# A change to a kernel

A Trainium2 kernel in Tile for eight cores. Each change is traced through the code before it is run; then its result is given, and at the end why.

## The reference

~~~python
import numpy as np
import jax
import jax.numpy as jnp
def _softmax(x, axis=-1):
    return jax.nn.softmax(x, axis=axis)
def _gelu(x):
    return jax.nn.gelu(x, approximate=True)
def _silu(x):
    return jax.nn.silu(x)
def _sigmoid(x):
    return jax.nn.sigmoid(x)
def _layernorm(x, axis=-1, eps=1e-05):
    m = jnp.mean(x, axis=axis, keepdims=True)
    v = jnp.var(x, axis=axis, keepdims=True)
    return (x - m) / jnp.sqrt(v + eps)
def _scatter_add(tgt, idx, src, axis=0):
    return tgt.at[idx].add(src)
def _segment_sum(src, seg, n):
    return jax.ops.segment_sum(src, seg, n)
kernel_name = 'mk_xattn_ffn_d1_seqx_r4_6b7252'
def setup_float32(seed: int=0):
    np.random.seed(seed)
    _w = jnp.asarray
    def _rec_inputs():
        import jax
        import jax.numpy as jnp
        _rk = jax.random.key(0)
        x = -0.000125 + 0.9999 * jax.random.normal(jax.random.fold_in(_rk, 1), (2, 512, 1024), jnp.float32)
        _lenS = 512 - jax.random.randint(jax.random.fold_in(_rk, 7), (2,), 0, max(1, 512 // 4) + 1, jnp.int32)
        _lenS2 = 1024 - jax.random.randint(jax.random.fold_in(_rk, 8), (2,), 0, max(1, 1024 // 4) + 1, jnp.int32)
        _ctx_4096P = jax.random.normal(jax.random.fold_in(_rk, 11), (2, 16, 1024), jnp.float32)
        _ctx_4096c = jax.random.dirichlet(jax.random.fold_in(_rk, 511), 0.3 * jnp.ones((16,), jnp.float32), (2, 1024))
        _ctx_4096t = jnp.einsum('bsk,bkd->bsd', _ctx_4096c, _ctx_4096P)
        _ctx_4096t = _ctx_4096t * jax.lax.rsqrt(jnp.mean(jnp.square(_ctx_4096t)) + 1e-12) * 0.953939
        ctx_4096 = -5.72187e-05 + 0.999849 * (_ctx_4096t + 0.3 * jax.random.normal(jax.random.fold_in(_rk, 611), (2, 1024, 1024), jnp.float32))
        return (x, ctx_4096)
    x, ctx_4096 = _rec_inputs()
    def _L0_xattn_setup():
        import jax, jax.numpy as jnp
        import numpy as np
        QMIN = 0.0
        QMAX = 255.0
        def fake_quant(x, scale, zp):
            s = scale.reshape(())
            z = zp.reshape(())
            q = jnp.clip(jnp.round(x / s + z), QMIN, QMAX)
            return (q - z) * s
        key = jax.random.key(0)
        k1, k2 = jax.random.split(key)
        B, M, K, N = (4, 512, 1024, 1024)
        x1 = jax.random.normal(k1, (B, M, K), dtype=jnp.float32)
        x2 = jax.random.normal(k2, (B, K, N), dtype=jnp.float32)
        x1_scale = jnp.full((1,), 8.0 / 255.0, dtype=jnp.float32)
        x1_zp = jnp.full((1,), 128.0, dtype=jnp.float32)
        x2_scale = jnp.full((1,), 8.0 / 255.0, dtype=jnp.float32)
        x2_zp = jnp.full((1,), 128.0, dtype=jnp.float32)
        return {'x1': x1, 'x2': x2, 'x1_scale': x1_scale, 'x1_zp': x1_zp, 'x2_scale': x2_scale, 'x2_zp': x2_zp}
    _L0_xattn_all = _L0_xattn_setup()
    _L0_xattn_in = {k: v for k, v in _L0_xattn_all.items() if k in ('x1_scale', 'x1_zp', 'x2_scale', 'x2_zp')}
    del _L0_xattn_all
    def _L0_ffn_setup():
        import jax, jax.numpy as jnp
        import numpy as np
        B, S, D_IN, D_OUT = (2, 512, 1024, 1024)
        E, K, R = (8, 2, 16)
        SCALING = 32.0 / 16.0
        key = jax.random.key(0)
        ks = jax.random.split(key, 6)
        x = jax.random.normal(ks[0], (B, S, D_IN), dtype=jnp.float32)
        gate_w = jax.random.normal(ks[1], (E, D_IN), dtype=jnp.float32) * 0.02
        base_w = jax.random.normal(ks[2], (D_OUT, D_IN), dtype=jnp.float32) * 0.02
        base_b = jax.random.normal(ks[3], (D_OUT,), dtype=jnp.float32) * 0.02
        lora_A = jax.random.normal(ks[4], (E, R, D_IN), dtype=jnp.float32) * 0.02
        lora_B = jax.random.normal(ks[5], (E, D_OUT, R), dtype=jnp.float32) * 0.02
        return {'x': x, 'gate_w': gate_w, 'base_w': base_w, 'base_b': base_b, 'lora_A': lora_A, 'lora_B': lora_B}
    _L0_ffn_all = _L0_ffn_setup()
    _L0_ffn_in = {k: v for k, v in _L0_ffn_all.items() if k in ('gate_w', 'base_w', 'base_b', 'lora_A', 'lora_B')}
    del _L0_ffn_all
    return {'x': x, 'ctx_4096': ctx_4096, 'L0_xattn_x1_scale': _L0_xattn_in['x1_scale'], 'L0_xattn_x1_zp': _L0_xattn_in['x1_zp'], 'L0_xattn_x2_scale': _L0_xattn_in['x2_scale'], 'L0_xattn_x2_zp': _L0_xattn_in['x2_zp'], 'L0_ffn_gate_w': _L0_ffn_in['gate_w'], 'L0_ffn_base_w': _L0_ffn_in['base_w'], 'L0_ffn_base_b': _L0_ffn_in['base_b'], 'L0_ffn_lora_A': _L0_ffn_in['lora_A'], 'L0_ffn_lora_B': _L0_ffn_in['lora_B']}
def reference_float32(x, ctx_4096, L0_xattn_x1_scale, L0_xattn_x1_zp, L0_xattn_x2_scale, L0_xattn_x2_zp, L0_ffn_gate_w, L0_ffn_base_w, L0_ffn_base_b, L0_ffn_lora_A, L0_ffn_lora_B):
    import jax
    import jax.numpy as jnp
    def _L0_xattn_ref(x1, x2, x1_scale, x1_zp, x2_scale, x2_zp):
        import jax, jax.numpy as jnp
        import numpy as np
        QMIN = 0.0
        QMAX = 255.0
        def fake_quant(x, scale, zp):
            s = scale.reshape(())
            z = zp.reshape(())
            q = jnp.clip(jnp.round(x / s + z), QMIN, QMAX)
            return (q - z) * s
        q1 = fake_quant(x1, x1_scale, x1_zp)
        q2 = fake_quant(x2, x2_scale, x2_zp)
        return jnp.matmul(q1, q2)
    def _L0_ffn_ref(x, gate_w, base_w, base_b, lora_A, lora_B):
        import jax, jax.numpy as jnp
        import numpy as np
        B, S, D_IN, D_OUT = (2, 512, 1024, 1024)
        E, K, R = (8, 2, 16)
        SCALING = 32.0 / 16.0
        gate_logits = jnp.einsum('bsd,ed->bse', x, gate_w)
        weights, selected = jax.lax.top_k(gate_logits, K)
        weights = jax.nn.softmax(weights.astype(jnp.float32), axis=2).astype(x.dtype)
        result = jnp.einsum('bsd,od->bso', x, base_w) + base_b
        w_full = jnp.sum(jax.nn.one_hot(selected, E, dtype=x.dtype) * weights[..., None], axis=2)
        low = jnp.einsum('bsd,erd->ebsr', x, lora_A)
        lora_out = jnp.einsum('ebsr,eor,bse->bso', low, lora_B, w_full)
        result = result + SCALING * lora_out
        return result
    x = x + _L0_xattn_ref(_layernorm(x, axis=-1), ctx_4096, L0_xattn_x1_scale, L0_xattn_x1_zp, L0_xattn_x2_scale, L0_xattn_x2_zp)
    x = x + _L0_ffn_ref(_layernorm(x, axis=-1), L0_ffn_gate_w, L0_ffn_base_w, L0_ffn_base_b, L0_ffn_lora_A, L0_ffn_lora_B)
    return x
_drawn_inputs = setup_float32
def setup_float32(seed=0):
    import zlib
    import numpy as np
    out = dict(_drawn_inputs(seed))
    spreads = {}
    factors = {'L0_ffn_gate_w': 8.0, 'L0_ffn_base_b': 64.0, 'L0_ffn_lora_A': 8.0, 'L0_ffn_lora_B': 8.0}
    for name, (base, spread) in spreads.items():
        noise = np.random.default_rng([zlib.crc32(name.encode()), seed]).standard_normal(out[name].shape)
        drawn = base * np.exp(spread * noise) if base else spread * noise
        out[name] = jnp.asarray(drawn.astype(out[name].dtype))
    for name, factor in factors.items():
        out[name] = (out[name] * factor).astype(out[name].dtype)
    return out
def setup_inputs():
    return {k: jnp.asarray(v).astype(jnp.bfloat16) for k, v in setup_float32(0).items()}
def reference(**inputs):
    out = reference_float32(**{k: v.astype(jnp.float32) for k, v in inputs.items()})
    return jax.tree.map(lambda v: v.astype(jnp.bfloat16), out)
~~~

## The kernel

This version passes the check below.

~~~python
from concourse import bass, mybir
from concourse.libnrt import PhysicalAddress, get_dma_mask_from_physical, logical_to_physical_core_id
from concourse.masks import make_identity
F32 = mybir.dt.float32
BF16 = mybir.dt.bfloat16
F16 = mybir.dt.float16
ALU = mybir.AluOpType
AF = mybir.ActivationFunctionType
ET = mybir.EngineType
P = 128
D = 1024
E = 8
R = 16
EPS = 1e-5
OFF = 1024.0
HALF = 512
Q = 256
AG = R + 1
QR = 32
def input_shard_spec():
    return {
        "x": ("core_a", ("core_b", "hbm"), None),
        "ctx_4096": ("core_a", None, None),
        "L0_ffn_lora_A": (("core_a", "core_b", "hbm"), None, None),
        "L0_ffn_gate_w": (("core_a", "core_b", "hbm"), None),
    }
def _phys(logical, arm):
    return logical_to_physical_core_id(logical % 128, arm.node_id_4, trn_type="TRN2")
def kernel(tc, ins, outs):
    nc = tc.nc
    out = outs[0][:, :, :].flatten_outer_dims()
    x = ins["x"][:, :, :].flatten_outer_dims()
    ctx = ins["ctx_4096"][:, :, :].flatten_outer_dims()
    W = ins["L0_ffn_base_w"][:, :]
    Bv = ins["L0_ffn_base_b"]
    A = ins["L0_ffn_lora_A"][:, :, :]
    LB, G = ins["L0_ffn_lora_B"][:, :, :], ins["L0_ffn_gate_w"][:, :]
    sc = [ins[f"L0_xattn_{n}"] for n in ("x1_scale", "x1_zp", "x2_scale", "x2_zp")]
    v, s, g, pe, sy = nc.vector, nc.scalar, nc.gpsimd, nc.tensor, nc.sync
    with (
        tc.sbuf_pool(name="const", bufs=1) as cp,
        tc.sbuf_pool(name="work", bufs=1) as wp,
        tc.psum_pool(name="pst", bufs=3) as pst,
        tc.psum_pool(name="psm", bufs=1) as psm,
    ):
        def col(nm, n=1, dt=F32):
            return cp.tile([P, n], dt, name=nm)
        eva = wp.tile([P, 8, 9, AG], BF16, name="eva")
        ev = [wp.tile([P, 8, 8 if q else 9, QR], BF16, name=f"ev{q}") for q in range(4)]
        res = [wp.tile([P, 8, Q], BF16, name=f"res{q}") for q in range(4)]
        mine = [wp.tile([P, Q], BF16, name=f"mine{q}") for q in range(4)]
        scal = col("scal", 4, BF16)
        idh = cp.tile([P, P], F16, name="idh")
        def load_scal(eng, i):
            eng.dma_start(scal[:, i : i + 1], sc[i][:].rearrange("(a b) -> a b", b=1).broadcast_to([P, 1]))
        with tc.manual_schedule():
            for i in (2, 3):
                load_scal(g, i)
            make_identity(nc, idh[:])
        with (
            tc.manual_schedule(),
            tc.collective(
                replica_groups=[list(range(8))],
                shared_outs=[t[:] for t in [eva] + ev + res],
                sems=15,
            ) as cc,
        ):
            nhalf = col("nhalf")
            v.memset(nhalf[:], -0.5)
            xt = wp.tile([P, D], BF16, name="xt")
            cv = ctx.rearrange("(h p j) n -> p h j n", h=2, j=4)
            ct = [wp.tile([P, 2, D], BF16, name=f"ct{c}") for c in range(4)]
            wa = wp.tile([QR + AG, D], BF16, name="wa")
            ws = wp.tile([3 * QR, D], BF16, name="ws")
            bvt = wp.tile([2, D], BF16, name="bvt")
            lbt = wp.tile([64, E, 256], BF16, name="lbt")
            def load_ctx(eng, j):
                eng.dma_start(ct[j // 2][:, j % 2], cv[:, j // 4, j % 4, :])
            sy.dma_start(xt[:, 0:HALF], x[:, 0:HALF])
            s.dma_start(xt[:, HALF:], x[:, HALF:])
            load_scal(s, 0)
            load_ctx(sy, 0)
            load_scal(s, 1)
            load_ctx(sy, 1)
            load_ctx(sy, 2)
            pid = nc.sync.partition_id()
            Wv = W.rearrange("(q r i) d -> q r i d", q=4, i=QR)
            sy.dma_start(wa[0:QR], Wv[0:1, bass.ds(pid, 1)].rearrange("q r i d -> q (r i) d"))
            load_ctx(sy, 3)
            onesm = cp.tile([P, P], BF16, name="onesm")
            v.memset(onesm[:], 1.0)
            warm = col("warm")
            s.activation(warm[:], nhalf[:], AF.Sigmoid)
            s.dma_start(wa[QR : QR + R, :], A.rearrange("e r d -> (e r) d"))
            s.dma_start(wa[QR + R :, :], G)
            for j in range(4, 8):
                load_ctx(sy, j)
            sy.dma_start(lbt[:], LB.rearrange("e (p j) r -> p e (j r)", j=16))
            sy.dma_start(ws[:], Wv[1:4, bass.ds(pid, 1)].rearrange("q r i d -> q (r i) d"))
            sy.dma_start(bvt[:], Bv[:].rearrange("(a b) -> a b", a=1).broadcast_to([2, D]))
            zt = cp.tile([P, HALF], BF16, name="zt")
            v.memset(zt[:], 0.0)
            onesc = col("onesc", 1, F16)
            v.memset(onesc[:], 1.0)
            onesr = cp.tile([2, P], BF16, name="onesr")
            v.memset(onesr[:], 1.0)
            idb = cp.tile([P, P], BF16, name="idb")
            dummy = psm.tile([P, HALF], F32, name="o1")
            def keep_warm(n):
                for _ in range(n):
                    pe.matmul(dummy[:], zt[:, 0:P], zt[:], start=True, stop=True)
            keep_warm(13)
            st1 = cp.tile([P, 2, 6], F32, name="st1")
            for h in range(2):
                v.bn_stats(st1[:, h, :], xt[:, h * HALF : (h + 1) * HALF])
            mv1 = col("mv1", 2)
            v.bn_aggr(mv1[:], st1[:])
            rstd1 = col("rstd1")
            ve1 = col("ve1")
            v.tensor_scalar(ve1[:], mv1[:, 1:2], EPS, None, op0=ALU.add)
            g.tensor_tensor(rstd1[:], ve1[:], nhalf[:], op=ALU.pow)
            v.tensor_copy(idb[:], idh[:])
            nm1 = col("nm1")
            v.tensor_scalar(nm1[:], mv1[:, 0:1], -1.0, None, op0=ALU.mult)
            rs = col("rs", 4)
            zo = col("zo", 4)
            def prep(i):
                v.reciprocal(rs[:, i : i + 1], scal[:, i : i + 1])
                v.tensor_scalar(zo[:, i + 1 : i + 2], scal[:, i + 1 : i + 2], OFF, None, op0=ALU.add)
            prep(0)
            prep(2)
            nz1 = col("nz1")
            rs1, z1o, rs2, z2o = rs[:, 0:1], zo[:, 1:2], rs[:, 2:3], zo[:, 3:4]
            q2 = [wp.tile([P, 2, D], F16, name=f"q2_{c}") for c in range(4)]
            def p1(eng, b, lo=0, hi=D):
                o_, i_ = q2[b // 2][:, b % 2, lo:hi], ct[b // 2][:, b % 2, lo:hi]
                if eng is s:
                    s.activation(o_, i_, AF.Identity, scale=rs2, bias=z2o)
                else:
                    eng.tensor_scalar(o_, i_, rs2, z2o, op0=ALU.mult, op1=ALU.add)
            y = [psm.tile([P, HALF], F32, name=f"y{h}") for h in range(2)]
            q1 = wp.tile([P, D], F16, name="q1")
            q1T = wp.tile([P, 2, 4, P], F16, name="q1T")
            def p2(b, lo=0, hi=D):
                o_ = q2[b // 2][:, b % 2, lo:hi]
                v.tensor_scalar(o_, o_, OFF, OFF + 255.0, op0=ALU.max, op1=ALU.min)
            def mm1(b, hs=(0, 1)):
                for h in hs:
                    pe.matmul(
                        y[h][:],
                        q1T[:, b // 4, b % 4, :],
                        q2[b // 2][:, b % 2, h * HALF : (h + 1) * HALF],
                        start=False,
                        stop=b == 7,
                    )
            a1 = col("a1")
            v.tensor_mul(a1[:], rstd1[:], rs1)
            nb1 = col("nb1")
            rcs = col("rcs")
            v.tensor_mul(rcs[:], rs1, rs2)
            v.tensor_scalar(nb1[:], nm1[:], a1[:], z1o, op0=ALU.mult, op1=ALU.add)
            L = cp.tile([P, P], BF16, name="L")
            v.tensor_scalar(L[:], idb[:], rcs[:], None, op0=ALU.mult)
            p1(s, 0)
            p1(g, 1)
            sha = wp.tile([P, 9, QR + AG], BF16, name="sha")
            shw = wp.tile([P, 3, 8, QR], BF16, name="shw")
            tpa = pst.tile([P, 8, QR + AG + 1], BF16, name="tp")
            for k in range(8):
                pe.transpose(tpa[:, k, 0 : QR + AG], wa[:, k * P : (k + 1) * P], idb[0 : QR + AG, 0 : QR + AG])
            smt = psm.tile([P, HALF], F32, name="sm")
            lg = smt[:, P : P + E * AG].rearrange("p (e r) -> p e r", r=AG)
            rsum = smt[:, HALF - 1 :]
            wsum = smt[:, 272 : 272 + QR + AG]
            s.copy(sha[:, 0:8], tpa[:, :, 0 : QR + AG])
            tpq = [pst.tile([P, 4, P], F16, name="tp") for _ in range(2)]
            def quant(eng, h):
                sl = slice(h * HALF, (h + 1) * HALF)
                eng.tensor_scalar(q1[:, sl], xt[:, sl], a1[:], nb1[:], op0=ALU.mult, op1=ALU.add)
            def clamp(h):
                sl = slice(h * HALF, (h + 1) * HALF)
                v.tensor_scalar(q1[:, sl], q1[:, sl], OFF, OFF + 255.0, op0=ALU.max, op1=ALU.min)
                for j in range(4):
                    pe.transpose(tpq[h][:, j, :], q1[:, bass.ds(h * HALF + j, P, step=4)], idh[:])
            quant(v, 0)
            quant(g, 1)
            nz2o = col("nz2o")
            v.tensor_scalar(nz2o[:], z2o, -1.0, None, op0=ALU.mult)
            clamp(0)
            cs = col("cs")
            v.tensor_mul(cs[:], scal[:, 0:1], scal[:, 2:3])
            mrx = col("mrx")
            v.tensor_mul(mrx[:], mv1[:, 0:1], rcs[:])
            ncz = col("ncz")
            v.tensor_mul(ncz[:], nz2o[:], cs[:])
            for h in range(2):
                sl = slice(h * HALF, (h + 1) * HALF)
                pe.matmul(y[h][:], L[:], xt[:, sl], start=True, stop=False)
            p2(0)
            for lo, hi in ((0, 1), (1, 4)):
                v.tensor_scalar(q1T[:, 0, lo:hi], tpq[0][:, lo:hi], z1o, None, op0=ALU.subtract)
            mm1(0)
            for k in range(8):
                pe.matmul(wsum, onesm[:], sha[:, k], start=k == 0, stop=k == 7)
            p1(s, 2)
            s.copy(sha[:, 8], wsum)
            p1(g, 3)
            p2(1)
            mm1(1)
            clamp(1)
            v.tensor_scalar(nz1[:], z1o, -1.0, None, op0=ALU.mult)
            p2(2)
            mm1(2)
            p2(3)
            mm1(3)
            p1(s, 4, 0, HALF)
            s.activation(q1T[:, 1], tpq[1][:], AF.Identity, bias=nz1[:])
            def share(i, dst, src):
                inc = cc.remote_dma_broadcast_einops(
                    dst, src, remote_sem=cc.sems[i], repeat="R p k q -> S p R k q"
                )
                cc.wait_inc(cc.sems[i], inc, acquire=[dst])
            share(0, eva[:], sha[:, :, QR:])
            p1(g, 4, HALF + Q, D)
            p1(g, 5, HALF, D)
            p1(g, 6, 0, HALF)
            p1(g, 7, HALF + Q, D)
            p1(v, 4, HALF, HALF + Q)
            for k in range(8):
                pe.matmul(rsum, q1T[:, k // 4, k % 4, :], onesc[:], start=k == 0, stop=k == 7)
            p1(v, 5, 0, HALF)
            p2(4)
            mm1(4)
            hib = col("hib", 1, BF16)
            s.copy(hib[:], rcs[:])
            hif = col("hif")
            s.copy(hif[:], hib[:])
            ecs = col("ecs")
            s.activation(ecs[:], rcs[:], AF.Square, scale=(EPS * D) ** 0.5)
            lof = col("lof")
            s.activation(lof[:], hif[:], AF.Identity, scale=-1.0, bias=rcs[:])
            p1(s, 7, HALF, HALF + Q)
            p2(5)
            mm1(5)
            p1(v, 6, HALF, D)
            L2 = cp.tile([P, P], BF16, name="L2")
            s.activation(L2[:], idb[:], AF.Identity, scale=lof[:])
            p2(6)
            mm1(6)
            p1(v, 7, 0, HALF)
            for h in (1, 0):
                p2(7, h * HALF, (h + 1) * HALF)
                mm1(7, (h,))
            ctr = col("ctr")
            v.tensor_scalar(ctr[:], rsum, nz2o[:], mrx[:], op0=ALU.mult, op1=ALU.subtract)
            corr = col("corr")
            v.tensor_mul(corr[:], rsum, ncz[:])
            R2 = cp.tile([2, P], BF16, name="R2")
            v.tensor_scalar(R2[:], onesr[:], lof[0:2], None, op0=ALU.mult)
            v.tensor_scalar(R2[0:1], onesr[0:1], hif[0:1], None, op0=ALU.mult)
            tpw = psm.tile([P, 8, 3, QR], BF16, name="o1")
            for k in range(8):
                pe.transpose(
                    tpw[:, k].rearrange("p c q -> p (c q)"), ws[:, k * P : (k + 1) * P], idb[0 : 3 * QR, 0 : 3 * QR]
                )
            lb2 = wp.tile([64, 16, E, R], BF16, name="lb2")
            def put_lb2(eng, lo, hi):
                (s.copy if eng is s else eng.tensor_copy)(
                    lb2[:, :, lo:hi].rearrange("p j e r -> p e j r"),
                    lbt[:, lo:hi].rearrange("p e (j r) -> p e j r", r=R),
                )
            share(1, ev[0][:], sha[:, :, 0:QR])
            put_lb2(g, 0, 8)
            xr = wp.tile([P, D], BF16, name="xr")
            ss = col("ss", 2)
            s.activation(xr[:, HALF:], y[1][:], AF.Identity, bias=ctr[:], accum_out=ss[:, 1:2])
            v.tensor_scalar(xr[:, 0:HALF], y[0][:], ctr[:], None, op0=ALU.add, op1=ALU.add, accum_out=ss[:, 0:1])
            v.tensor_copy(shw[:, 0], tpw[:, :, 0])
            share(2, ev[1][:], shw[:, 0])
            junk = wp.tile([P, D], BF16, name="junk")
            vv = col("vv", 2)
            for h in (1, 0):
                sl = slice(h * HALF, (h + 1) * HALF)
                s.activation(junk[:, sl], xr[:, sl], AF.Square, accum_out=vv[:, h : h + 1])
            xrT = wp.tile([P, 8, P], BF16, name="xrT")
            def turn(h):
                tpx = pst.tile([P, 4, P], BF16, name="tp")
                for k in range(4):
                    pe.transpose(tpx[:, k, :], xr[:, (h * 4 + k) * P : (h * 4 + k + 1) * P], idb[:])
                v.tensor_copy(xrT[:, h * 4 : h * 4 + 4], tpx[:])
            turn(1)
            nmean = col("nmean")
            v.tensor_scalar(nmean[:], ss[:, 0:1], ss[:, 1:2], -1.0 / D, op0=ALU.add, op1=ALU.mult)
            turn(0)
            dmean = cp.tile([P, P], BF16, name="dmean")
            v.tensor_scalar(dmean[:], idb[:], nmean[:], None, op0=ALU.mult)
            v.tensor_copy(shw[:, 1:], tpw[:, :, 1:].rearrange("p k c q -> p c k q"))
            m2 = col("m2")
            g.tensor_mul(m2[:], nmean[:], nmean[:])
            g.tensor_scalar(m2[:], m2[:], -1.0 * D, ecs[:], op0=ALU.mult, op1=ALU.add)
            rr = col("rr")
            vs = col("vs")
            g.tensor_add(m2[:], m2[:], vv[:, 1:2])
            g.tensor_add(vs[:], vv[:, 0:1], m2[:])
            g.tensor_tensor(rr[:], vs[:], nhalf[:], op=ALU.pow)
            rstd = col("rstd")
            g.tensor_scalar(rstd[:], rr[:], 32.0, 0.0, op0=ALU.mult, op1=ALU.add)
            def add_rest(h):
                sl = slice(h * HALF, (h + 1) * HALF)
                pe.matmul(y[h][:], L2[:], xt[:, sl], start=False, stop=True, skip_group_check=True)
                pe.matmul(y[h][:], R2[:], bvt[:, sl], start=False, stop=True, skip_group_check=True)
            add_rest(0)
            x2b = wp.tile([P, D], F32, name="x2b")
            def put_x2b(h):
                s.activation(x2b[:, h * HALF : (h + 1) * HALF], y[h][:], AF.Identity, scale=cs[:], bias=corr[:])
            put_x2b(0)
            for q in (2, 3):
                share(q + 1, ev[q][:], shw[:, q - 1])
            for i, k in enumerate((4, 5, 6, 7, 0, 1, 2, 3)):
                pe.matmul(lg, xrT[:, k, :], eva[:, :, k, :], start=i == 0, stop=False)
            pe.matmul(lg, dmean[:], eva[:, :, 8, :], start=False, stop=True)
            mbs = cp.tile([P, P], BF16, name="mbs")
            mb = psm.tile([P, P], F32, name="o1")
            pe.matmul(mb[:], onesm[:], dmean[:], start=True, stop=True)
            s.copy(mbs[:], mb[:])
            BT = wp.tile([P, D], BF16, name="BT")
            def put_BT(h):
                BTv = BT[:, h * HALF : (h + 1) * HALF].rearrange("q (p j) -> q j p", j=16)
                s.copy(BTv, tpb[:, :, h * 32 : (h + 1) * 32])
            o = [psm.tile([P, Q], F32, name=nm) for nm in ("o0", "o1", "y0", "y1")]
            xnT = wp.tile([P, 8, P], BF16, name="xnT")
            def mm2(q, ks=range(8)):
                for k in ks:
                    pe.matmul(o[q][:], (xnT if q else xrT)[:, k, :], ev[q][:, :, k, :], start=k == 0, stop=False)
                if not q and ks[-1] == 7:
                    pe.matmul(o[q][:], dmean[:], ev[q][:, :, 8, :], start=False, stop=False)
            top = col("top", 8)
            v.max(top[:], lg[:, :, R])
            dl = col("dl", E)
            v.tensor_scalar(dl[:], lg[:, :, R], top[:, 1:2], None, op0=ALU.subtract)
            z = col("z", E)
            v.scalar_tensor_tensor(z[:], lg[:, :, R], top[:, 0:1], dl[:], op0=ALU.subtract, op1=ALU.add)
            tpb = pst.tile([P, 16, 64], BF16, name="tp")
            for j in range(16):
                pe.transpose(tpb[:, j, :], lb2[:, j].rearrange("p e r -> p (e r)"), idb[0:64, 0:64])
            mm2(0, range(5))
            sg = col("sg", E)
            s.activation(sg[:], z[:], AF.Sigmoid, scale=rstd[:])
            put_BT(0)
            put_BT(1)
            wm = col("wm", E)
            v.tensor_scalar(wm[:], dl[:], 0.0, 2.0, op0=ALU.is_ge, op1=ALU.mult)
            lowm = cp.tile([P, E, R], F32, name="lowm")
            v.tensor_mul(lowm[:], lg[:, :, 0:R], wm[:].unsqueeze(2).broadcast_to([P, E, R]))
            wl = cp.tile([P, E, R], BF16, name="wl")
            v.tensor_mul(wl[:], lowm[:], sg[:].unsqueeze(2).broadcast_to([P, E, R]))
            tpl = pst.tile([P, P], BF16, name="tp")
            pe.transpose(tpl[:], wl[:].rearrange("p e r -> p (e r)"), idb[:])
            wlT = cp.tile([P, P], BF16, name="wlT")
            v.tensor_copy(wlT[:], tpl[:])
            def centre(eng, h):
                sl = slice(h * 4, h * 4 + 4)
                eng.tensor_tensor(xnT[:, sl], xrT[:, sl], mbs[:].unsqueeze(1).broadcast_to([P, 4, P]), op=ALU.add)
            centre(g, 1)
            centre(v, 0)
            def finish(q):
                cl = slice(q * Q, (q + 1) * Q)
                pe.matmul(o[q][:], wlT[:], BT[:, cl], start=False, stop=True)
                v.scalar_tensor_tensor(mine[q][:], o[q][:], rstd[:], x2b[:, cl], op0=ALU.mult, op1=ALU.add)
            mm2(0, range(5, 8))
            finish(0)
            add_rest(1)
            put_x2b(1)
            for q in (1, 2, 3):
                mm2(q)
                finish(q)
            def sem(q, r):
                if r >= 4:
                    return cc.sems[5 + q]
                if q < 2 and r == 1:
                    return cc.sems[13 + q]
                return cc.sems[9 + q]
            outv = out.rearrange("(r p) f -> p r f", p=P)
            for arm in tc.SwitchCoreId([ET.Pool, ET.SP]):
                me = arm.logical % 8
                base = arm.logical - me
                if me:
                    dst = _phys(base, arm)
                    mask = get_dma_mask_from_physical(arm.pa.phys, dst)
                    pa = PhysicalAddress.from_phys(dst)
                    for q in range(4):
                        cc.remote_dma(
                            res[q][:, me, :],
                            mine[q][:],
                            remote_sem=sem(q, me),
                            pid=pa.pnc,
                            routing_id=pa.rid,
                            dma_engine_mask=mask,
                        )
                else:
                    bits = [0] + [
                        get_dma_mask_from_physical(_phys(base + r, arm), arm.pa.phys).bit_count()
                        for r in range(1, 8)
                    ]
                    def store(eng, q, lo, hi):
                        src = res[q][:, lo:hi] if lo else mine[q][:].unsqueeze(1)
                        if lo:
                            cc.wait_inc(sem(q, lo), sum(bits[lo:hi]), acquire=[src])
                        eng.dma_start(outv[:, lo:hi, q * Q : (q + 1) * Q], src)
                    for eng, q, lo, hi in (
                        (sy, 0, 0, 1),
                        (g, 0, 1, 2),
                        (sy, 1, 0, 1),
                        (g, 1, 1, 2),
                        (sy, 2, 0, 1),
                        (sy, 0, 2, 4),
                        (sy, 0, 4, 8),
                        (sy, 3, 0, 1),
                        (sy, 1, 2, 4),
                        (sy, 1, 4, 8),
                        (sy, 2, 1, 4),
                        (sy, 2, 4, 8),
                        (sy, 3, 1, 4),
                        (sy, 3, 4, 8),
                    ):
                        store(eng, q, lo, hi)
~~~

## The check

Each version is built for the chip and then run in the instruction-level simulator with its race detector on. The run must end, and the outputs must be finite and agree with the reference within bounds. A version can fail by a data race, a semaphore race, a deadlock, NaN or inf, wrong values, a read of memory that it has not written, or a refusal by the build. The simulator fills memory that was never written with NaN and refuses most reads of bytes that still belong to an earlier tile. Tile gives a tile its slot at its first write; tiles of one tag take their slots in the order in which the code first writes them, while other ready work may be reordered; a deadlock over slots is found when the kernel is built. The race detector takes semaphore waits and drains, with what follows from them, as order. Queue order serves between TensorE's matmuls and transposes, except in the row-tile case below; on another engine it does not order a compute instruction's write after an earlier compute instruction's read, whatever the distance. It also counts as data races, when nothing orders them, two engines on one PSUM bank and 32-partition quadrant, reads included; two matmuls from different row tiles of one tiling mode into one bank and quadrant; and two Pool instructions in which different Q7 cores both read or both write the same 16 partitions, the cores being counted from each operand's start partition. A wait on an engine's compute instruction covers its earlier compute instructions. Most reads of SBUF or PSUM bytes last written under another tensor's name are refused, padding included.

## Change 1, to the kernel above

~~~diff
--- before.py
+++ after.py
@@ -72,7 +72,7 @@
             ct = [wp.tile([P, 2, D], BF16, name=f"ct{c}") for c in range(4)]
             wa = wp.tile([QR + AG, D], BF16, name="wa")
             ws = wp.tile([3 * QR, D], BF16, name="ws")
-            bvt = wp.tile([2, D], BF16, name="bvt")
+            bvt = wp.tile([P, D], BF16, name="bvt")
             lbt = wp.tile([64, E, 256], BF16, name="lbt")
             def load_ctx(eng, j):
                 eng.dma_start(ct[j // 2][:, j % 2], cv[:, j // 4, j % 4, :])
@@ -97,7 +97,10 @@
                 load_ctx(sy, j)
             sy.dma_start(lbt[:], LB.rearrange("e (p j) r -> p e (j r)", j=16))
             sy.dma_start(ws[:], Wv[1:4, bass.ds(pid, 1)].rearrange("q r i d -> q (r i) d"))
-            sy.dma_start(bvt[:], Bv[:].rearrange("(a b) -> a b", a=1).broadcast_to([2, D]))
+            sy.dma_start(bvt[0:2], Bv[:].rearrange("(a b) -> a b", a=1).broadcast_to([2, D]))
+            v.memset(bvt[:], 0.0)
+            R2 = cp.tile([P, P], BF16, name="R2")
+            v.memset(R2[:], 0.0)
             zt = cp.tile([P, HALF], BF16, name="zt")
             v.memset(zt[:], 0.0)
             onesc = col("onesc", 1, F16)
@@ -236,7 +239,7 @@
             hif = col("hif")
             s.copy(hif[:], hib[:])
             ecs = col("ecs")
-            s.activation(ecs[:], rcs[:], AF.Square, scale=(EPS * D) ** 0.5)
+            s.activation(ecs[:], rcs[:], AF.Square, scale=0.5 * EPS**0.5)
             lof = col("lof")
             s.activation(lof[:], hif[:], AF.Identity, scale=-1.0, bias=rcs[:])
             p1(s, 7, HALF, HALF + Q)
@@ -255,9 +258,7 @@
             v.tensor_scalar(ctr[:], rsum, nz2o[:], mrx[:], op0=ALU.mult, op1=ALU.subtract)
             corr = col("corr")
             v.tensor_mul(corr[:], rsum, ncz[:])
-            R2 = cp.tile([2, P], BF16, name="R2")
-            v.tensor_scalar(R2[:], onesr[:], lof[0:2], None, op0=ALU.mult)
-            v.tensor_scalar(R2[0:1], onesr[0:1], hif[0:1], None, op0=ALU.mult)
+            v.tensor_scalar(R2[0:2], onesr[:], lof[0:2], None, op0=ALU.mult)
             tpw = psm.tile([P, 8, 3, QR], BF16, name="o1")
             for k in range(8):
                 pe.transpose(
@@ -276,12 +277,14 @@
             s.activation(xr[:, HALF:], y[1][:], AF.Identity, bias=ctr[:], accum_out=ss[:, 1:2])
             v.tensor_scalar(xr[:, 0:HALF], y[0][:], ctr[:], None, op0=ALU.add, op1=ALU.add, accum_out=ss[:, 0:1])
             v.tensor_copy(shw[:, 0], tpw[:, :, 0])
+            nmean = col("nmean")
+            v.tensor_scalar(nmean[:], ss[:, 0:1], ss[:, 1:2], -1.0 / D, op0=ALU.add, op1=ALU.mult)
             share(2, ev[1][:], shw[:, 0])
             junk = wp.tile([P, D], BF16, name="junk")
             vv = col("vv", 2)
             for h in (1, 0):
                 sl = slice(h * HALF, (h + 1) * HALF)
-                s.activation(junk[:, sl], xr[:, sl], AF.Square, accum_out=vv[:, h : h + 1])
+                s.activation(junk[:, sl], xr[:, sl], AF.Square, scale=0.5 * D**-0.5, accum_out=vv[:, h : h + 1])
             xrT = wp.tile([P, 8, P], BF16, name="xrT")
             def turn(h):
                 tpx = pst.tile([P, 4, P], BF16, name="tp")
@@ -289,22 +292,21 @@
                     pe.transpose(tpx[:, k, :], xr[:, (h * 4 + k) * P : (h * 4 + k + 1) * P], idb[:])
                 v.tensor_copy(xrT[:, h * 4 : h * 4 + 4], tpx[:])
             turn(1)
-            nmean = col("nmean")
-            v.tensor_scalar(nmean[:], ss[:, 0:1], ss[:, 1:2], -1.0 / D, op0=ALU.add, op1=ALU.mult)
             turn(0)
+            v.tensor_scalar(R2[0:1], onesr[0:1], hif[0:1], None, op0=ALU.mult)
             dmean = cp.tile([P, P], BF16, name="dmean")
             v.tensor_scalar(dmean[:], idb[:], nmean[:], None, op0=ALU.mult)
             v.tensor_copy(shw[:, 1:], tpw[:, :, 1:].rearrange("p k c q -> p c k q"))
             m2 = col("m2")
             g.tensor_mul(m2[:], nmean[:], nmean[:])
-            g.tensor_scalar(m2[:], m2[:], -1.0 * D, ecs[:], op0=ALU.mult, op1=ALU.add)
-            rr = col("rr")
+            g.tensor_scalar(m2[:], m2[:], -0.25, ecs[:], op0=ALU.mult, op1=ALU.add)
+            rstd = col("rstd")
+            rstd2 = col("rstd2")
             vs = col("vs")
             g.tensor_add(m2[:], m2[:], vv[:, 1:2])
             g.tensor_add(vs[:], vv[:, 0:1], m2[:])
-            g.tensor_tensor(rr[:], vs[:], nhalf[:], op=ALU.pow)
-            rstd = col("rstd")
-            g.tensor_scalar(rstd[:], rr[:], 32.0, 0.0, op0=ALU.mult, op1=ALU.add)
+            g.tensor_tensor(rstd2[:], vs[:], nhalf[:], op=ALU.pow)
+            g.tensor_scalar(rstd[:], rstd2[:], 0.5, 0.0, op0=ALU.mult, op1=ALU.add)
             def add_rest(h):
                 sl = slice(h * HALF, (h + 1) * HALF)
                 pe.matmul(y[h][:], L2[:], xt[:, sl], start=False, stop=True, skip_group_check=True)
@@ -336,22 +338,24 @@
                     pe.matmul(o[q][:], dmean[:], ev[q][:, :, 8, :], start=False, stop=False)
             top = col("top", 8)
             v.max(top[:], lg[:, :, R])
-            dl = col("dl", E)
-            v.tensor_scalar(dl[:], lg[:, :, R], top[:, 1:2], None, op0=ALU.subtract)
-            z = col("z", E)
-            v.scalar_tensor_tensor(z[:], lg[:, :, R], top[:, 0:1], dl[:], op0=ALU.subtract, op1=ALU.add)
+            gl = col("gl", E)
+            v.tensor_copy(gl[:], lg[:, :, R])
+            nmid = col("nmid")
+            v.tensor_scalar(nmid[:], top[:, 0:1], top[:, 1:2], -0.5, op0=ALU.add, op1=ALU.mult)
+            wm = col("wm", E)
+            v.tensor_scalar(wm[:], gl[:], top[:, 1:2], 2.0, op0=ALU.is_ge, op1=ALU.mult)
+            nmr = col("nmr")
+            v.tensor_mul(nmr[:], nmid[:], rstd2[:])
+            lowm = cp.tile([P, E, R], F32, name="lowm")
+            v.tensor_mul(lowm[:], lg[:, :, 0:R], wm[:].unsqueeze(2).broadcast_to([P, E, R]))
             tpb = pst.tile([P, 16, 64], BF16, name="tp")
             for j in range(16):
                 pe.transpose(tpb[:, j, :], lb2[:, j].rearrange("p e r -> p (e r)"), idb[0:64, 0:64])
             mm2(0, range(5))
             sg = col("sg", E)
-            s.activation(sg[:], z[:], AF.Sigmoid, scale=rstd[:])
+            s.activation(sg[:], gl[:], AF.Sigmoid, scale=rstd2[:], bias=nmr[:])
             put_BT(0)
             put_BT(1)
-            wm = col("wm", E)
-            v.tensor_scalar(wm[:], dl[:], 0.0, 2.0, op0=ALU.is_ge, op1=ALU.mult)
-            lowm = cp.tile([P, E, R], F32, name="lowm")
-            v.tensor_mul(lowm[:], lg[:, :, 0:R], wm[:].unsqueeze(2).broadcast_to([P, E, R]))
             wl = cp.tile([P, E, R], BF16, name="wl")
             v.tensor_mul(wl[:], lowm[:], sg[:].unsqueeze(2).broadcast_to([P, E, R]))
             tpl = pst.tile([P, P], BF16, name="tp")
@@ -411,13 +415,13 @@
                         (sy, 0, 0, 1),
                         (g, 0, 1, 2),
                         (sy, 1, 0, 1),
+                        (sy, 0, 2, 4),
+                        (sy, 0, 4, 8),
                         (g, 1, 1, 2),
                         (sy, 2, 0, 1),
-                        (sy, 0, 2, 4),
-                        (sy, 0, 4, 8),
-                        (sy, 3, 0, 1),
                         (sy, 1, 2, 4),
                         (sy, 1, 4, 8),
+                        (sy, 3, 0, 1),
                         (sy, 2, 1, 4),
                         (sy, 2, 4, 8),
                         (sy, 3, 1, 4),
~~~

### Trace

**Step 1. The hunks in order.**
- `bvt` grows from `[2, D]` to `[P, D]`, BF16, still 2048 bytes per partition.
- The bias DMA now targets `bvt[0:2]`. After it come `v.memset(bvt[:], 0.0)`, a new `R2 = [P, P]` and its memset.
- `ecs` takes scale `0.5 * EPS**0.5`.
- The old `R2` allocation goes. `R2[0:2]` is written with `lof`, and the `hif` row write moves behind `turn(0)`.
- `nmean` moves in front of `share(2, ...)`.
- `vv` squares use scale `0.5 * D**-0.5`.
- `m2` uses -0.25, `rr` is replaced by `rstd2`, and `rstd = 0.5 * rstd2`.
- `dl` and `z` are replaced by `gl`, `nmid`, `nmr`. `wm` and `lowm` move up, and the sigmoid gains a bias.
- The core 0 store list is reordered: `(sy, 0, 2, 4)` and `(sy, 0, 4, 8)` come earlier, `(sy, 3, 0, 1)` later.

**Step 2. Who holds the bytes of `bvt` when they are read?** The writers in code order are `sy.dma_start(bvt[0:2], Bv...)` and then `v.memset(bvt[:], 0.0)`. The reader is `pe.matmul(y[h][:], R2[:], bvt[:, sl], ...)` in `add_rest`.

The memset covers partitions 0 to 127, so rows 0 and 1 are included. The two writes overlap there, and Tile derives a write-after-write dependency from the code order. The memset therefore waits for the DMA's full semaphore count and then puts 0.0 over the bias. No later line writes `bvt`.

With h=0, `sl` is columns 0 to 511; with h=1 it is 512 to 1023. In both, every one of the 128 rows of the moving operand is zero. The product with `R2` is exactly zero in all 512 columns, so the bias never enters `y[h]`.

**Step 3. Could the bias arrive some other way?** `Bv` is named in its binding and in that one DMA. `put_x2b` uses `bias=corr[:]`, which is `rsum * ncz`, the zero-point correction and not the layer bias. `finish` adds `x2b` to the scaled product. No other path carries `L0_ffn_base_b`.

**Step 4. How large is the loss?** The setup draws `base_b` as normal times 0.02 and multiplies by 64, so its spread is about 1.28, with extremes over 1024 columns near 4. The output is dominated by the attention product: 1024 terms of about unit size give a spread near 32. Every column of every row is therefore off by its bias, about 4% of the output spread in RMS and up to about 12% at the worst columns. BF16 rounding is about 0.4% at most. The check's numeric bounds are not printed, but the error is systematic and an order of magnitude above rounding.

**Step 5. Does the same pair race or hang instead?** A race would need the memset and the DMA to be unordered. Tile records the overlap of `bvt[0:2]` with `bvt[:]`, and the wait follows from it. The VectorE queue then stalls at this memset until the late `sy` DMA lands. The `sy` DMAs ahead of it (`xt`, `ct`, `wa`, `lbt`, `ws`) write first-use tiles and need nothing from VectorE, so the stall ends. The cost is time only.

**Step 6. Is `R2` itself sound?** The order on VectorE is memset of all rows, then `R2[0:2]` with `lof`, then `R2[0:1]` with `hif[0:1]`. All come before `add_rest(0)` in the code. Row 0 ends as the high part, row 1 as the low part, rows 2 to 127 as zeros. `hif` and `lof` are written by ScalarE before both uses. As a stationary `[128, 128]` operand it matches `bvt`'s 128 rows, and no row is unwritten, so NaN does not come from here. `onesr[:]` has 2 partitions, the same as the output slice.

**Step 7. The variance scaling.** The Square with scale `0.5 / sqrt(1024)` accumulates 0.25/D times the sum of squares. `m2` is `-0.25 * nmean^2 + ecs`, with `ecs = 0.25 * EPS * rcs^2`. So `vs` is a quarter of variance plus epsilon, its power -0.5 is 2/std, and half of that is 1/std. The old code had `32 * (D * var)^-0.5`, which is the same value. `nmean` reads both columns of `ss`, which the ScalarE and VectorE accumulating instructions above it write first.

**Step 8. The gate.** The old argument was `rstd * (2l - t0 - t1)`. The new one is `rstd2 * gl + nmid * rstd2`, with `nmid = -0.5 * (t0 + t1)`, giving `2 * rstd * (l - (t0 + t1)/2)`. These are equal. `gl` is an F32 copy of `lg[:, :, R]`, so `gl >= top[:, 1:2]` selects the same two experts, and `wm` is 2.0 or 0.0.

The new VectorE instructions take at most one tensor from PSUM each: `tensor_copy` reads `lg`, and `lowm` reads `lg` with `wm` in SBUF. That meets the one-PSUM-input rule of the Trainium skill's "PSUM — Partial Sum Buffer". `rstd2` comes from GpSimd before `nmr`, and `nmr` precedes the activation that reads it.

**Step 9. PSUM sharing.** `lg`, `rsum` and `wsum` lie in one bank of `sm`. The moved `lowm` read is by VectorE, as are `max` and the copy. The last matmuls into that bank are those of `lg`, which the reads depend on. The ScalarE activation now reads `gl` in SBUF. After the `lg` matmuls no second engine enters the bank.

**Step 10. The stores.** The `g` order stays (0,1,2) then (1,1,2). On `sy`, q=0 waits on `sems[9]` for `lo=2` and on `sems[5]` for `lo=4`. q=1 waits on `sems[10]` and `sems[6]`. q=2 and q=3 with `lo=1` wait on `sems[11]` and `sems[12]`. Each pair of increments and wait is unchanged, and the remote senders do not wait for core 0's stores, so the reordering closes no cycle.

**Step 11. Weighing.** The rescaling, the gate rewrite and the store order preserve the result. The decisive fault is the zeroing of `bvt` after its load, which is certain under code-order dependencies. The run should end with finite outputs that lack the FFN bias. The remaining doubt is that the numeric bounds are unseen and might be wide enough for a 4% error.

Verdict before the run: it gives wrong values (chance of passing: 6 in 100).

### Result

The version gave wrong values.

~~~text
AssertionError: relative error 4.372584e-02 > 2e-2
assert 0.04372584099786952 < 0.02
~~~

## Trying a fix

Step 2 found it: `v.memset(bvt[:], 0.0)` wipes the bias just loaded. The message's relative error, 4.372584e-02 against 2e-2, matches the roughly 4% loss of step 4. The zeros must precede the load, so the two lines change places.

~~~diff
--- before.py
+++ after.py
@@ -98,6 +98,6 @@
             sy.dma_start(lbt[:], LB.rearrange("e (p j) r -> p e (j r)", j=16))
             sy.dma_start(ws[:], Wv[1:4, bass.ds(pid, 1)].rearrange("q r i d -> q (r i) d"))
+            v.memset(bvt[:], 0.0)
             sy.dma_start(bvt[0:2], Bv[:].rearrange("(a b) -> a b", a=1).broadcast_to([2, D]))
-            v.memset(bvt[:], 0.0)
             R2 = cp.tile([P, P], BF16, name="R2")
             v.memset(R2[:], 0.0)
~~~

The overlap now makes the load wait for the memset, so rows 0 and 1 end as the bias and rows 2 to 127 as zeros. The memset waits for nothing, and the load is the last `sy` DMA before the stores, so no cycle arises. No size changes. The rescaled variance and the gate are algebraically equal to the old forms; a numerical slip hidden behind the lost bias is the small remaining risk. Chance of passing: 94 in 100.

The patched version passed the check.

The pass confirms that moving `v.memset(bvt[:], 0.0)` in front of the load cures the fault; the patched version was not run on a chip. Both writes are still ordered, now with the bias last. The load must now wait for the VectorE memset. The change is kept whole, and its other hunks were not tested one by one. The code shows no other place to mend.

## Why change 1 failed

The rule that decides the case is Tile's: overlapping writes to one tile keep their code order, so the later line owns the bytes, and since both writes are ordered no race is reported. It comes from the code and Tile's dependencies. Before the change, `bvt` had two rows, both filled by the load, and no memset of it existed. A chip would compute the same wrong output.

The trace in hindsight. The trace's verdict was right. Step 2 decided it, by quoting both writes to `bvt` and seeing that the memset includes rows 0 and 1 and comes later. Steps 3 and 4 hold as well: no other path carries the bias, and the predicted loss is close to the reported one. The result settles step 11's doubt about unseen bounds: the limit is 2e-2. The patched version keeps the rescaling, the gate rewrite and the store order, which supports the closings of steps 7, 8 and 10 in the simulator.

To carry over. When a tile is widened and zero-filled around a smaller DMA load, check that a fill that covers the loaded rows stands before the load in the code: Tile orders the two overlapping writes as written, so a later whole-tile memset erases the load without any race report.
